# A change to a kernel

A Trainium2 kernel in Tile for eight cores. Each change is traced through the code before it is run; then its result is given, and at the end why.

## The inputs

From the reference program:

~~~python
kernel_name = 'mk_seq_postln_d1_jaxref_r4_6c9aba'
~~~

The reference program's inputs, by name, type and shape, before any split over the cores:

~~~text
L0_attn_x: bfloat16 [1, 4096, 256]
L0_attn_Wq: bfloat16 [256, 256]
L0_attn_bq: bfloat16 [256]
L0_attn_Wk: bfloat16 [256, 64]
L0_attn_bk: bfloat16 [64]
L0_attn_Wv: bfloat16 [256, 64]
L0_attn_bv: bfloat16 [64]
L0_attn_Wo: bfloat16 [256, 256]
L0_attn_bo: bfloat16 [256]
L0_ffn_W_r: bfloat16 [256, 256]
L0_ffn_W_k: bfloat16 [256, 256]
L0_ffn_W_v: bfloat16 [256, 256]
L0_ffn_mu_r: bfloat16 [256]
L0_ffn_mu_k: bfloat16 [256]
~~~

## The kernel

This version passes the check below.

~~~python
import itertools
from concourse import bass, mybir
from concourse.libnrt import PhysicalAddress, get_dma_mask_from_physical, logical_to_physical_core_id
from concourse.masks import make_identity
BF = mybir.dt.bfloat16
F32 = mybir.dt.float32
ACT = mybir.ActivationFunctionType
ALU = mybir.AluOpType
ENG = mybir.EngineType
NEG = -(2.0**100)
def input_shard_spec():
    return {}
def kernel(tc, ins, outs):
    nc = tc.nc
    x = ins["L0_attn_x"]
    out = outs[0]
    groups = [list(range(8))]
    with (
        tc.sbuf_pool(name="const", bufs=1) as cp,
        tc.sbuf_pool(name="work", bufs=2) as wp,
        tc.psum_pool(name="ps_s", bufs=2) as ps_s,
        tc.psum_pool(name="ps_o", bufs=1) as ps_o,
        tc.psum_pool(name="ps_a", bufs=3) as ps_a,
        tc.manual_schedule(engines={ENG.PE, ENG.Activation, ENG.DVE, ENG.Pool}),
    ):
        braw = cp.tile([1, 320], BF, name="braw")
        brow = cp.tile([128, 704], BF, name="brow")
        x_sb = cp.tile([128, 5, 256], BF, name="x_sb")
        wq = cp.tile([128, 2, 256], BF, name="wq")
        wk = cp.tile([128, 2, 64], BF, name="wk")
        wv = cp.tile([128, 2, 64], BF, name="wv")
        wo = cp.tile([128, 2, 256], BF, name="wo")
        wr = cp.tile([128, 2, 256], BF, name="wr")
        wkf = cp.tile([128, 2, 256], BF, name="wkf")
        wvf = cp.tile([128, 2, 256], BF, name="wvf")
        vm = cp.tile([16, 128], BF, name="vm")
        junk = cp.tile([128, 128], BF, name="junk")
        dummy = cp.tile([128, 1], F32, name="dummy")
        ident = cp.tile([128, 128], BF, name="ident")
        row0 = cp.tile([128, 128], BF, name="row0")
        nhalf = cp.tile([128, 1], F32, name="nhalf")
        gm = cp.tile([128, 4], F32, name="gm")
        mm = cp.tile([128, 64], BF, name="mm")
        mx = cp.tile([128, 64], BF, name="mx")
        lm = cp.tile([128, 2, 128], BF, name="lm")
        lx = cp.tile([128, 2, 128], BF, name="lx")
        tbl = cp.tile([128, 2, 8], F32, name="tbl")
        core = cp.tile([128, 2], F32, name="core")
        wk2 = cp.tile([128, 2, 4, 2, 16], BF, name="wk2")
        wq2 = cp.tile([128, 2, 2, 4, 32], BF, name="wq2")
        xT = cp.tile([128, 2, 640], BF, name="xT")
        kr = cp.tile([128, 640], BF, name="kr")
        k4 = cp.tile([128, 4, 640], BF, name="k4")
        qT = cp.tile([128, 2, 514], BF, name="qT")
        vv = cp.tile([128, 9, 4, 32], BF, name="vv")
        vx = cp.tile([128, 4, 2, 4, 32], BF, name="vx")
        starts = [0, 128, 256, 384, 512, 64, 192, 320, 448]
        muc = cp.tile([128, 8], F32, name="muc")
        rl = cp.tile([128, 5, 16], F32, name="rl")
        o_sb = cp.tile([128, 5, 256], BF, name="o_sb")
        zT = cp.tile([128, 2, 514], BF, name="zT")
        z_sb = cp.tile([128, 5, 256], BF, name="z_sb")
        mine = cp.tile([128, 4, 256], BF, name="mine")
        every = cp.tile([128, 7, 4, 256], BF, name="every")
        outv = out[0].rearrange("(r t p) f -> t p r f", r=8, t=4)
        def kxn(ap):
            return ap.rearrange("(o p) n -> p o n", p=128)
        def xrows(start, n):
            return x[0, bass.ds(start, n), :].rearrange("(t p) c -> p t c", p=128)
        pid = nc.sync.partition_id()
        nc.scalar.dma_start(wk[:], kxn(ins["L0_attn_Wk"][:, :]))
        nc.scalar.dma_start(wq[:], kxn(ins["L0_attn_Wq"][:, :]))
        nc.sync.dma_start(x_sb[:, 1:3, :], xrows(pid * 512, 256))
        nc.sync.dma_start(x_sb[:, 0:1, :], xrows((pid * 512 + 3968) % 4096, 128))
        nc.sync.dma_start(x_sb[:, 3:5, :], xrows(pid * 512 + 256, 256))
        nc.sync.dma_start(wv[:], kxn(ins["L0_attn_Wv"][:, :]))
        nc.sync.dma_start(wkf[:], kxn(ins["L0_ffn_W_k"][:, :]))
        for e in range(2):
            for jj in range(2):
                nc.sync.dma_start(wo[64 * jj : 64 * jj + 64, e, :],
                                  ins["L0_attn_Wo"].rearrange("(g j e d) n -> j e g d n", g=4, j=2, e=2)[jj, e])
        nc.sync.dma_start(wr[:], kxn(ins["L0_ffn_W_r"][:, :]))
        nc.sync.dma_start(wvf[:], kxn(ins["L0_ffn_W_v"][:, :]))
        nc.gpsimd.dma_start(braw[:, 0:256], ins["L0_attn_bq"][:].unsqueeze(0))
        nc.gpsimd.dma_start(braw[:, 256:320], ins["L0_attn_bk"][:].unsqueeze(0))
        nc.vector.memset(junk[:], 0.0)
        nc.scalar.activation(dummy[:], junk[:, 0:1], ACT.Exp)
        nc.vector.memset(ident[:], 0.0)
        nc.vector.memset(mm[:], 0.0)
        nc.gpsimd.affine_select(out=ident[:], in_=ident[:], compare_op=ALU.not_equal, fill=1.0,
                                base=0, pattern=[[-1, 128]], channel_multiplier=1)
        for hf in range(2):
            rows = slice(64 * hf, 64 * hf + 64)
            nc.gpsimd.affine_select(out=mm[rows, :], in_=mm[rows, :], compare_op=ALU.is_ge, fill=NEG,
                                    base=0, pattern=[[1, 64]], channel_multiplier=-1)
        nc.vector.memset(brow[:], 0.0)
        nc.vector.memset(row0[:], 0.0)
        nc.vector.memset(row0[0:1, :], 1.0)
        nc.vector.memset(lm[:], 0.0)
        nc.vector.memset(tbl[:], 0.0)
        nc.vector.memset(tbl[:, 0, 0:1], 1.0)
        nc.vector.memset(tbl[:, 1, 1:8], 1.0)
        nc.vector.memset(nhalf[:], -0.5)
        nc.vector.memset(vv[:, :, :, 16:32], 1.0)
        nc.vector.memset(vm[:], 0.0)
        nc.vector.memset(vx[0:64, :, 1], 0.0)
        nc.vector.memset(vx[64:128, :, 0], 0.0)
        for e in range(2):
            nc.vector.tensor_copy(wk2[:, :, :, e, :], wk[:].rearrange("p o (g d) -> p o g d", g=4))
        for o in range(2):
            nc.vector.tensor_copy(wq2[:, o].rearrange("p j g r -> p g j r"),
                                  wq[:, o, :].rearrange("p (g j r) -> p g j r", g=4, j=2))
        nc.vector.tensor_copy(brow[0:1, 256:384].rearrange("a (g e d) -> a g e d", g=4, e=2),
                              braw[:, 256:320].rearrange("a (g d) -> a g d", g=4).unsqueeze(2).to_broadcast([1, 4, 2, 16]))
        nc.vector.tensor_copy(brow[0:1, 0:256].rearrange("a (j g r) -> a g j r", j=2, g=4),
                              braw[:, 0:256].rearrange("a (g j r) -> a g j r", g=4, j=2))
        ppid = nc.gpsimd.partition_id()
        nc.gpsimd.tensor_copy(core[:], tbl[:, :, bass.ds(ppid, 1)].rearrange("p a b -> p (a b)"))
        nc.gpsimd.dma_start(brow[0:1, 384:448], ins["L0_attn_bv"][:].unsqueeze(0))
        nc.gpsimd.dma_start(vm[0:2, :], ins["L0_ffn_mu_r"][:].rearrange("(o p) -> o p", p=128))
        nc.gpsimd.dma_start(vm[2:4, :], ins["L0_ffn_mu_k"][:].rearrange("(o p) -> o p", p=128))
        nc.gpsimd.dma_start(brow[0:1, 448:704], ins["L0_attn_bo"][:].unsqueeze(0))
        def part(shape, dtype=F32):
            return ps_a.tile([128] + shape, dtype, name="part", tag="a")
        def masks():
            for hf in range(2):
                rows = slice(64 * hf, 64 * hf + 64)
                idr = ident[rows, 64 * hf : 64 * hf + 64]
                nc.vector.tensor_copy(lm[rows, :, 64:128], idr.unsqueeze(1).to_broadcast([64, 2, 64]))
                nc.vector.tensor_copy(lx[rows].rearrange("p a (b c) -> p (a b) c", b=2),
                                      idr.unsqueeze(1).to_broadcast([64, 4, 64]))
            nc.vector.tensor_reduce(gm[:], ident[:].rearrange("p (h i d) -> p i h d", h=2, i=4), axis=mybir.AxisListType.XY,
                                    op=ALU.add)
            nc.vector.tensor_scalar(mx[:], mm[:], -1.0, NEG, op0=ALU.mult, op1=ALU.add)
            for hf in range(2):
                nc.vector.memset(lm[64 * hf : 64 * hf + 1, :, 64:128], 0.0)
                nc.vector.memset(mm[64 * hf : 64 * hf + 1, :], NEG)
            for hf in range(2):
                row = slice(64 * hf, 64 * hf + 1)
                nc.gpsimd.tensor_copy(lm[row, 1, 0:64], core[row, 0:1].to_broadcast([1, 64]))
                nc.gpsimd.tensor_copy(lx[row, 1, :].rearrange("p (b c) -> p b c", b=2)[:, :, 1:64],
                                      core[row, 0:1].unsqueeze(1).to_broadcast([1, 2, 63]))
        warm_ps = ps_o.tile([128, 2, 256], F32, name="warm_ps", tag="o")
        xtp = ps_s.tile([128, 8, 2, 128], BF, name="xtp", tag="s")
        def warm(n):
            for i in range(n):
                nc.tensor.matmul(warm_ps[:, 0, :], lhsT=junk[:], rhs=junk[:, 0:1].to_broadcast([128, 256]), start=True, stop=True)
        def columns(dst, src, n):
            pc = part([16], BF)
            nc.tensor.transpose(pc[:], src[:], ident[0:16, 0:16])
            nc.vector.tensor_copy(dst, pc[:, 0:n])
        def copy(eng, dst, src):
            if eng == "v":
                nc.vector.tensor_copy(dst, src)
            else:
                nc.scalar.copy(dst, src)
        def xt(t):
            for o in range(2):
                nc.tensor.transpose(xtp[:, t, o, :], x_sb[:, t, 128 * o : 128 * o + 128], ident[:])
        def xt_copy(t0, t1, eng):
            for t in range(t0, t1):
                copy(eng, xT[:, :, 128 * t : 128 * t + 128], xtp[:, t])
        def kproj(t0, t1, eng):
            c0, c1 = 128 * t0, 128 * t1
            pk = part([256], F32)
            for o in range(2):
                nc.tensor.matmul(pk[:, 0 : c1 - c0], lhsT=wk2[:, o].rearrange("p g e d -> p (g e d)"),
                                 rhs=xT[:, o, c0:c1], start=(o == 0), stop=False)
            nc.tensor.matmul(pk[:, 0 : c1 - c0], lhsT=brow[:, 256:384], rhs=row0[:, 0:1].to_broadcast([128, c1 - c0]), start=False, stop=True)
            copy(eng, kr[:, c0:c1], pk[:, 0 : c1 - c0])
        def kmask(t0, t1, which=range(4)):
            c0, c1 = 128 * t0, 128 * t1
            for i in which:
                nc.vector.tensor_scalar(k4[:, i, c0:c1], kr[:, c0:c1], gm[:, i : i + 1], None, op0=ALU.mult)
        def qproj(t, eng):
            n = 1 if t == 0 else 128
            q0 = 127 if t == 0 else 128 * t
            d0 = 512 if t == 0 else q0 - 128
            pq = part([2, 128], F32)
            for jj in range(2):
                for o in range(2):
                    nc.tensor.matmul(pq[:, jj, 0:n], lhsT=wq2[:, o, jj].rearrange("p g r -> p (g r)"),
                                     rhs=xT[:, o, q0 : q0 + n], start=(jj == 0 and o == 0), stop=False, skip_group_check=True)
                nc.tensor.matmul(pq[:, jj, 0:n], lhsT=brow[:, 128 * jj : 128 * jj + 128],
                                 rhs=row0[:, 0:1].to_broadcast([128, n]), start=False, stop=(jj == 1), skip_group_check=True)
            copy(eng, qT[:, :, d0 : d0 + n], pq[:, :, 0:n])
        def vproj(w0, w1):
            pv = part([4, 64], F32)
            for w in range(w0, w1):
                for o in range(2):
                    nc.tensor.matmul(pv[:, w - w0, :], lhsT=xT[:, o, starts[w] : starts[w] + 128], rhs=wv[:, o, :],
                                     start=(w == w0 and o == 0), stop=False, skip_group_check=True)
            n = w1 - w0
            nc.tensor.matmul(pv[:, 0:n, :], lhsT=row0[:, 0:128], rhs=brow[:, 384:448].unsqueeze(1).to_broadcast([128, n, 64]),
                             start=False, stop=True, skip_group_check=True)
            nc.vector.tensor_copy(vv[:, w0:w1, :, 0:16], pv[:, 0:n, :].rearrange("p w (g d) -> p w g d", g=4))
            e1 = min(w1, 4)
            if w0 < e1:
                for par in range(2):
                    q = slice(64 * par, 64 * par + 64)
                    nc.gpsimd.tensor_copy(vx[q, w0:e1, par], vv[q, w0:e1])
        def head(v, jj):
            return 4 * (v // 2) + 2 * jj + v % 2
        probs = {}
        ids = itertools.count()
        pend = {}
        def scores(p, kind, fill_n=0):
            s = ps_s.tile([128, 1024], F32, name="s", tag="s")
            if kind == 2:
                l, m = lx[:, 1 if p == 0 else 0, :], mx
            else:
                l, m = lm[:, 1 if p + kind == 0 else 0, :], mm
            for hf in list(range(2)) * (fill_n + 1):
                rows = slice(64 * hf, 64 * hf + 64)
                nc.tensor.matmul(s[:, 512 * hf : 512 * hf + 512], lhsT=l[rows],
                                 rhs=m[rows, :].unsqueeze(1).to_broadcast([64, 8, 64]),
                                 start=True, stop=False, skip_group_check=True)
            for i in range(4):
                for hf in range(2):
                    rows = slice(64 * hf, 64 * hf + 64)
                    c = 512 * hf + 128 * i
                    for par in range(2) if kind == 2 else (kind,):
                        b = 2 * p + par
                        if kind == 2:
                            dst, k0, n = s[64 * par : 64 * par + 64, c : c + 128], 64 * b, 64
                        else:
                            dst, k0, n = s[:, c : c + 128], 64 + 64 * b, 128
                        nc.tensor.matmul(dst, lhsT=k4[rows, i, k0 : k0 + n], rhs=qT[rows, :, 64 * b : 64 * b + 64],
                                         start=False, stop=(i == 3), skip_group_check=True)
            pr = wp.tile([128, 1024], BF, name=f"p{kind}", tag=f"p{kind}")
            nc.scalar.activation(pr[:], s[:], ACT.Exp, scale=0.25)
            probs[p, kind] = pr
        def pcols(g):
            c = 512 * (g // 2) + 256 * (g % 2)
            return slice(c, c + 256)
        def values(p):
            po = ps_o.tile([128, 2, 256], F32, name="po", tag="o")
            probs["o"] = po
            for par in range(2):
                win = (5 + p) if par == 0 else p + 1
                for g in range(4):
                    nc.tensor.matmul(po[32 * g : 32 * g + 32, par, :], lhsT=vv[:, win, g, :],
                                     rhs=probs[p, par][:, pcols(g)], start=(par == 0), stop=False, skip_group_check=True)
                for g in range(4):
                    nc.tensor.matmul(po[32 * g : 32 * g + 32, par, :], lhsT=vx[:, p, par, g, :],
                                     rhs=probs[p, 2][:, pcols(g)], start=False, stop=(par == 1), skip_group_check=True)
        def values_out(t, eng):
            n = 1 if t == 0 else 64
            a = 1 if t == 0 else 2
            oT = cp.tile([128, 4, 2, 64], BF, name=f"oT{next(ids)}")
            copy(eng, oT[:, :, 0:a, 0:n].rearrange("p f a q -> p a f q"),
                 probs["o"][:, 0:a, 0 : 4 * n].rearrange("p a (f q) -> p a f q", f=4))
            pend["oT", t] = oT
        def normalize(t):
            n, oT = rows_of(t), pend["oT", t]
            pt = part([16, 32], BF)
            for f in range(4):
                nc.tensor.transpose(pt[0:n, 4 * f : 4 * f + 4, :].rearrange("p g d -> p (g d)"),
                                    oT[:, f].rearrange("p a q -> p (a q)")[:, 0:n], ident[:])
            nc.vector.reciprocal(rl[0:n, t, :], pt[0:n, :, 16])
            nc.vector.tensor_tensor(o_sb[0:n, t, :].rearrange("p (h d) -> p h d", h=16), pt[0:n, :, 0:16],
                                    rl[0:n, t, :].unsqueeze(2).to_broadcast([n, 16, 16]), op=ALU.mult)
        def scores_halo():
            s = ps_s.tile([128, 2, 512], F32, name="s", tag="s")
            for i in range(4):
                for hf in range(2):
                    rows = slice(64 * hf, 64 * hf + 64)
                    nc.tensor.matmul(s[:, hf, 2 * i : 2 * i + 2], lhsT=k4[rows, i, 0:128], rhs=qT[rows, :, 512:513],
                                     start=(i == 0), stop=(i == 3), skip_group_check=True)
            ph = wp.tile([128, 2, 8], BF, name="ph", tag="ph")
            nc.scalar.activation(ph[:], s[:, :, 0:8], ACT.Exp, scale=0.25)
            probs["halo"] = ph
        def values_halo():
            ph = probs["halo"]
            po = ps_o.tile([128, 2, 256], F32, name="po", tag="o")
            probs["o"] = po
            for g in range(4):
                c = 4 * (g % 2)
                nc.tensor.matmul(po[32 * g : 32 * g + 32, 0, 0:4], lhsT=vv[:, 0, g, :], rhs=ph[:, g // 2, c : c + 4],
                                 start=True, stop=True, skip_group_check=True)
        def layernorm(dst, src, n, eng="v"):
            st = cp.tile([128, 6], F32, name=f"st{next(ids)}")
            mv = cp.tile([128, 2], F32, name=f"mv{next(ids)}")
            ve = cp.tile([128, 2], F32, name=f"ve{next(ids)}")
            nc.vector.bn_stats(st[0:n, :], src)
            nc.vector.bn_aggr(mv[0:n, :], st[0:n, :])
            nc.vector.tensor_scalar(ve[0:n, 1:2], mv[0:n, 1:2], 1e-5, None, op0=ALU.add)
            nc.gpsimd.tensor_tensor(ve[0:n, 0:1], ve[0:n, 1:2], nhalf[0:n, :], op=ALU.pow)
            if eng == "v":
                return lambda: nc.vector.tensor_scalar(dst, src, mv[0:n, 0:1], ve[0:n, 0:1], op0=ALU.subtract,
                                                       op1=ALU.mult)
            nc.vector.scalar_tensor_tensor(ve[0:n, 1:2], mv[0:n, 0:1], -1.0, ve[0:n, 0:1], op0=ALU.mult, op1=ALU.mult)
            return lambda: nc.scalar.activation(dst, src, ACT.Identity, scale=ve[0:n, 0:1], bias=ve[0:n, 1:2])
        def rows_of(t):
            return 1 if t == 0 else 128
        def o_transpose(t, eng):
            n = rows_of(t)
            pt = part([2, 128], BF)
            for o in range(2):
                nc.tensor.transpose(pt[:, o, 0:n], o_sb[0:n, t, 128 * o : 128 * o + 128], ident[0:n, 0:n])
            oT = cp.tile([128, 2, 128], BF, name=f"oTn{next(ids)}")
            copy(eng, oT[:, :, 0:n], pt[:, :, 0:n])
            pend["oTn", t] = oT
        def project_out(t):
            n, oT = rows_of(t), pend["oTn", t]
            y = part([256])
            xs = slice(127, 128) if t == 0 else slice(0, 128)
            nc.tensor.matmul(y[0:n, :], lhsT=ident[:, xs], rhs=x_sb[:, t, :], start=True, stop=False)
            nc.tensor.matmul(y[0:n, :], lhsT=row0[:, 0:n], rhs=brow[:, 448:704], start=False, stop=False)
            for o in range(2):
                nc.tensor.matmul(y[0:n, :], lhsT=oT[:, o, 0:n], rhs=wo[:, o, :], start=False, stop=(o == 1))
            pend["z", t] = layernorm(z_sb[0:n, t, :], y[0:n, :], n)
        def z_apply(t):
            pend["z", t]()
        def z_transpose(t):
            n = rows_of(t)
            pz = part([2, 128], BF)
            for o in range(2):
                nc.tensor.transpose(pz[:, o, 0:n], z_sb[0:n, t, 128 * o : 128 * o + 128], ident[0:n, 0:n])
            if t == 0:
                nc.vector.tensor_scalar(zT[:, :, 0:1], pz[:, :, 0:1], core[:, 1:2], None, op0=ALU.mult)
            else:
                nc.vector.tensor_copy(zT[:, :, 128 * t - 127 : 128 * t + 1], pz[:])
        wT = {}
        def ffn_weight(name, eng):
            w = {"r": wr, "k": wkf, "v": wvf}[name]
            pw = part([2, 256], BF)
            for co in range(2):
                for do in range(2):
                    nc.tensor.transpose(pw[:, co, 128 * do : 128 * do + 128],
                                        w[:, do, 128 * co : 128 * co + 128], ident[:])
            wt = cp.tile([128, 2, 256], BF, name=f"w{name}T")
            if name == "v":
                if eng == "v":
                    nc.vector.tensor_scalar(wt[:], pw[:], 0.5, None, op0=ALU.mult)
                else:
                    nc.scalar.activation(wt[:], pw[:], ACT.Copy, scale=0.5)
            else:
                copy(eng, wt[:], pw[:])
            wT[name] = wt
        def ffn_scale(name, s, eng):
            ws = cp.tile([128, 2, 256], BF, name=f"w{name}T{s}")
            for co in range(2):
                c = 4 * s + (0 if name == "r" else 2) + co
                eng.tensor_scalar(ws[:, co, :], wT[name][:, co, :], muc[:, c : c + 1], None, op0=ALU.mult)
            wT[name, s] = ws
        def zs(t, s, o):
            c = 128 * t - 127 - s
            return zT[:, o, c : c + 128]
        def ffn_k(t):
            pk = part([2, 128], F32)
            for m in range(2):
                for s in range(2):
                    for o in range(2):
                        nc.tensor.matmul(pk[:, m, :], lhsT=wT["k", s][:, o, 128 * m : 128 * m + 128], rhs=zs(t, s, o),
                                         start=(m == 0 and s == 0 and o == 0), stop=(m == 1 and s == 1 and o == 1),
                                         skip_group_check=True)
            kl = cp.tile([128, 2, 128], BF, name=f"kl{next(ids)}")
            nc.scalar.activation(kl[:], pk[:], ACT.Relu)
            ka = cp.tile([128, 2, 128], BF, name=f"ka{next(ids)}")
            nc.vector.tensor_tensor(ka[:], kl[:], kl[:], op=ALU.mult)
            pend["ka", t] = ka
        def ffn_r(t):
            pr = part([256], F32)
            for s in range(2):
                for o in range(2):
                    nc.tensor.matmul(pr[:], lhsT=zs(t, s, o), rhs=wT["r", s][:, o, :],
                                     start=(s == 0 and o == 0), stop=(s == 1 and o == 1))
            th = cp.tile([128, 256], F32, name=f"th{next(ids)}")
            nc.scalar.activation(th[:], pr[:], ACT.Tanh, scale=0.5)
            pend["th", t] = th
        def ffn_v(t):
            ka = pend["ka", t]
            pv = part([256], F32)
            for m in range(2):
                nc.tensor.matmul(pv[:], lhsT=ka[:, m, :], rhs=wT["v"][:, m, :], start=(m == 0), stop=(m == 1))
            gt = cp.tile([128, 256], F32, name=f"gt{next(ids)}")
            nc.vector.scalar_tensor_tensor(gt[:], pend["th", t][:], 1.0, pv[:], op0=ALU.add, op1=ALU.mult)
            u = cp.tile([128, 256], F32, name=f"u{next(ids)}")
            (nc.gpsimd if t < 4 else nc.vector).tensor_tensor(u[:], gt[:], z_sb[:, t, :], op=ALU.add)
            pend["out", t] = layernorm(mine[:, t - 1, :], u[:], 128)
        def out_apply(t):
            pend["out", t]()
        def send(cc, t):
            for arm in tc.SwitchCoreId([ENG.Pool, ENG.SP], n=256):
                rank = arm.logical % 8
                if rank:
                    dst = logical_to_physical_core_id(arm.logical - rank, arm.node_id_4, trn_type="TRN2")
                    pa = PhysicalAddress.from_phys(dst, node_id=arm.node_id_4)
                    cc.remote_dma(every[:, rank - 1, t, :], mine[:, t, :], remote_sem=cc.sems[t], pid=pa.pnc,
                                  routing_id=pa.rid, dma_engine_mask=get_dma_mask_from_physical(arm.pa.phys, dst))
                else:
                    if t == 0:
                        cc.wait_entry_barrier(synchronizes=[every[:]])
                    inc = 0
                    for r in range(1, 8):
                        src = logical_to_physical_core_id(arm.logical + r, arm.node_id_4, trn_type="TRN2")
                        inc += bin(get_dma_mask_from_physical(src, arm.pa.phys)).count("1")
                    cc.wait_inc(cc.sems[t], inc, acquire=[every[:, :, t, :]])
                    nc.sync.dma_start(outv[t][:, 0, :], mine[:, t, :])
                    nc.sync.dma_start(outv[t][:, 1:8, :], every[:, :, t, :])
        warm(15)
        xt(1)
        xt_copy(1, 2, "v")
        xt(0)
        warm(1)
        xt_copy(0, 1, "s")
        masks()
        warm(2)
        xt(2)
        xt(3)
        xt(4)
        kproj(0, 2, "s")
        qproj(1, "v")
        kmask(0, 2)
        xt_copy(2, 3, "s")
        xt_copy(3, 4, "s")
        xt_copy(4, 5, "s")
        warm(4)
        scores(0, 0)
        kproj(2, 4, "v")
        qproj(2, "v")
        kmask(2, 4)
        scores(0, 1)
        vproj(0, 2)
        vproj(5, 6)
        scores(0, 2)
        columns(muc[:, 0:4], vm, 4)
        nc.vector.tensor_scalar(muc[:, 4:8], muc[:, 0:4], -1.0, 1.0, op0=ALU.mult, op1=ALU.add)
        ffn_weight("r", "v")
        scores(1, 0)
        values(0)
        values_out(1, "v")
        qproj(0, "v")
        ffn_scale("r", 0, nc.gpsimd)
        vproj(2, 3)
        vproj(6, 7)
        normalize(1)
        scores(1, 1)
        kproj(4, 5, "v")
        qproj(3, "v")
        kmask(4, 5)
        o_transpose(1, "s")
        scores(1, 2)
        project_out(1)
        vproj(3, 5)
        vproj(7, 9)
        ffn_scale("r", 1, nc.vector)
        scores(2, 0)
        values(1)
        values_out(2, "v")
        z_apply(1)
        scores_halo()
        qproj(4, "v")
        normalize(2)
        scores(2, 1)
        z_transpose(1)
        values_halo()
        values_out(0, "s")
        ffn_weight("k", "v")
        o_transpose(2, "s")
        normalize(0)
        scores(2, 2)
        project_out(2)
        ffn_scale("k", 0, nc.vector)
        o_transpose(0, "s")
        scores(3, 0)
        values(2)
        values_out(3, "v")
        project_out(0)
        ffn_scale("k", 1, nc.vector)
        z_apply(2)
        normalize(3)
        scores(3, 1)
        z_transpose(2)
        ffn_weight("v", "s")
        z_apply(0)
        o_transpose(3, "s")
        scores(3, 2)
        z_transpose(0)
        project_out(3)
        ffn_k(2)
        ffn_k(1)
        values(3)
        values_out(4, "v")
        ffn_r(1)
        ffn_v(1)
        normalize(4)
        z_apply(3)
        ffn_r(2)
        o_transpose(4, "s")
        z_transpose(3)
        with tc.collective(replica_groups=groups, shared_outs=[every[:]], sems=4) as cc:
            ffn_v(2)
            project_out(4)
            out_apply(1)
            send(cc, 0)
            ffn_k(3)
            ffn_r(3)
            z_apply(4)
            out_apply(2)
            ffn_v(3)
            send(cc, 1)
            z_transpose(4)
            ffn_k(4)
            ffn_r(4)
            out_apply(3)
            ffn_v(4)
            send(cc, 2)
            out_apply(4)
            send(cc, 3)
~~~

## The check

Each version is built for the chip and then run in the instruction-level simulator with its race detector on. The run must end, and the outputs must be finite and agree with the reference within bounds. A version can fail by a data race, a semaphore race, a deadlock, NaN or inf, wrong values, a read of memory that it has not written, or a refusal by the build. The simulator fills memory that was never written with NaN and refuses most reads of bytes that still belong to an earlier tile. Tile gives a tile its slot at its first write; tiles of one tag take their slots in the order in which the code first writes them, while other ready work may be reordered; a deadlock over slots is found when the kernel is built.

## Change 1, to the kernel above

~~~diff
--- before.py
+++ after.py
@@ -24,15 +24,19 @@
         tc.manual_schedule(engines={ENG.PE, ENG.Activation, ENG.DVE, ENG.Pool}),
     ):
         braw = cp.tile([1, 320], BF, name="braw")
-        brow = cp.tile([128, 704], BF, name="brow")
+        brow = cp.tile([128, 384], BF, name="brow")
         x_sb = cp.tile([128, 5, 256], BF, name="x_sb")
         wq = cp.tile([128, 2, 256], BF, name="wq")
         wk = cp.tile([128, 2, 64], BF, name="wk")
         wv = cp.tile([128, 2, 64], BF, name="wv")
         wo = cp.tile([128, 2, 256], BF, name="wo")
-        wr = cp.tile([128, 2, 256], BF, name="wr")
-        wkf = cp.tile([128, 2, 256], BF, name="wkf")
-        wvf = cp.tile([128, 2, 256], BF, name="wvf")
+        wrT = cp.tile([128, 2, 256], BF, name="wrT")
+        wkT = cp.tile([128, 2, 256], BF, name="wkT")
+        wvT = cp.tile([128, 2, 256], BF, name="wvT")
+        bv = cp.tile([128, 64], BF, name="bv")
+        bo = cp.tile([128, 256], BF, name="bo")
+        xb = cp.tile([128, 5, 256], F32, name="xb")
+        cols = cp.tile([128, 3], F32, name="cols")
         vm = cp.tile([16, 128], BF, name="vm")
         junk = cp.tile([128, 128], BF, name="junk")
         dummy = cp.tile([128, 1], F32, name="dummy")
@@ -70,17 +74,20 @@
         pid = nc.sync.partition_id()
         nc.scalar.dma_start(wk[:], kxn(ins["L0_attn_Wk"][:, :]))
         nc.scalar.dma_start(wq[:], kxn(ins["L0_attn_Wq"][:, :]))
-        nc.sync.dma_start(x_sb[:, 1:3, :], xrows(pid * 512, 256))
-        nc.sync.dma_start(x_sb[:, 0:1, :], xrows((pid * 512 + 3968) % 4096, 128))
-        nc.sync.dma_start(x_sb[:, 3:5, :], xrows(pid * 512 + 256, 256))
-        nc.sync.dma_start(wv[:], kxn(ins["L0_attn_Wv"][:, :]))
-        nc.sync.dma_start(wkf[:], kxn(ins["L0_ffn_W_k"][:, :]))
+        nc.sync.dma_start_transpose(xT[:, :, 128:384], x[0, bass.ds(pid * 512, 256), :])
+        nc.sync.dma_start_transpose(xT[:, :, 0:128], x[0, bass.ds((pid * 512 + 3968) % 4096, 128), :])
+        nc.sync.dma_start_transpose(xT[:, :, 384:640], x[0, bass.ds(pid * 512 + 256, 256), :])
+        nc.scalar.dma_start(wv[:], kxn(ins["L0_attn_Wv"][:, :]))
+        nc.scalar.dma_start(bv[:], ins["L0_attn_bv"][:].partition_broadcast(128))
+        nc.sync.dma_start(x_sb[:, 1:5, :], xrows(pid * 512, 512))
+        nc.sync.dma_start(x_sb[0:1, 0, :], x[0, bass.ds((pid * 512 + 4095) % 4096, 1), :])
         for e in range(2):
             for jj in range(2):
                 nc.sync.dma_start(wo[64 * jj : 64 * jj + 64, e, :],
                                   ins["L0_attn_Wo"].rearrange("(g j e d) n -> j e g d n", g=4, j=2, e=2)[jj, e])
-        nc.sync.dma_start(wr[:], kxn(ins["L0_ffn_W_r"][:, :]))
-        nc.sync.dma_start(wvf[:], kxn(ins["L0_ffn_W_v"][:, :]))
+        nc.sync.dma_start_transpose(wkT[:], ins["L0_ffn_W_k"][:, :])
+        nc.sync.dma_start_transpose(wrT[:], ins["L0_ffn_W_r"][:, :])
+        nc.sync.dma_start_transpose(wvT[:], ins["L0_ffn_W_v"][:, :])
         nc.gpsimd.dma_start(braw[:, 0:256], ins["L0_attn_bq"][:].unsqueeze(0))
         nc.gpsimd.dma_start(braw[:, 256:320], ins["L0_attn_bk"][:].unsqueeze(0))
         nc.vector.memset(junk[:], 0.0)
@@ -116,10 +123,9 @@
                               braw[:, 0:256].rearrange("a (g j r) -> a g j r", g=4, j=2))
         ppid = nc.gpsimd.partition_id()
         nc.gpsimd.tensor_copy(core[:], tbl[:, :, bass.ds(ppid, 1)].rearrange("p a b -> p (a b)"))
-        nc.gpsimd.dma_start(brow[0:1, 384:448], ins["L0_attn_bv"][:].unsqueeze(0))
+        nc.gpsimd.dma_start(bo[:], ins["L0_attn_bo"][:].partition_broadcast(128))
         nc.gpsimd.dma_start(vm[0:2, :], ins["L0_ffn_mu_r"][:].rearrange("(o p) -> o p", p=128))
         nc.gpsimd.dma_start(vm[2:4, :], ins["L0_ffn_mu_k"][:].rearrange("(o p) -> o p", p=128))
-        nc.gpsimd.dma_start(brow[0:1, 448:704], ins["L0_attn_bo"][:].unsqueeze(0))
         def part(shape, dtype=F32):
             return ps_a.tile([128] + shape, dtype, name="part", tag="a")
         def masks():
@@ -141,7 +147,7 @@
                 nc.gpsimd.tensor_copy(lx[row, 1, :].rearrange("p (b c) -> p b c", b=2)[:, :, 1:64],
                                       core[row, 0:1].unsqueeze(1).to_broadcast([1, 2, 63]))
         warm_ps = ps_o.tile([128, 2, 256], F32, name="warm_ps", tag="o")
-        xtp = ps_s.tile([128, 8, 2, 128], BF, name="xtp", tag="s")
+        warm_ps = ps_o.tile([128, 2, 256], F32, name="warm_ps", tag="o")
         def warm(n):
             for i in range(n):
                 nc.tensor.matmul(warm_ps[:, 0, :], lhsT=junk[:], rhs=junk[:, 0:1].to_broadcast([128, 256]), start=True, stop=True)
@@ -154,24 +160,24 @@
                 nc.vector.tensor_copy(dst, src)
             else:
                 nc.scalar.copy(dst, src)
-        def xt(t):
-            for o in range(2):
-                nc.tensor.transpose(xtp[:, t, o, :], x_sb[:, t, 128 * o : 128 * o + 128], ident[:])
-        def xt_copy(t0, t1, eng):
-            for t in range(t0, t1):
-                copy(eng, xT[:, :, 128 * t : 128 * t + 128], xtp[:, t])
         def kproj(t0, t1, eng):
             c0, c1 = 128 * t0, 128 * t1
             pk = part([256], F32)
             for o in range(2):
                 nc.tensor.matmul(pk[:, 0 : c1 - c0], lhsT=wk2[:, o].rearrange("p g e d -> p (g e d)"),
-                                 rhs=xT[:, o, c0:c1], start=(o == 0), stop=False)
-            nc.tensor.matmul(pk[:, 0 : c1 - c0], lhsT=brow[:, 256:384], rhs=row0[:, 0:1].to_broadcast([128, c1 - c0]), start=False, stop=True)
+                                 rhs=xT[:, o, c0:c1], start=(o == 0), stop=(o == 1))
             copy(eng, kr[:, c0:c1], pk[:, 0 : c1 - c0])
+        def bias_columns():
+            pc = part([3])
+            for i in range(3):
+                nc.tensor.matmul(pc[:, i : i + 1], lhsT=brow[:, 128 * i : 128 * i + 128], rhs=row0[:, 0:1],
+                                 start=(i == 0), stop=(i == 2), skip_group_check=True)
+            nc.vector.tensor_copy(cols[:], pc[:])
         def kmask(t0, t1, which=range(4)):
             c0, c1 = 128 * t0, 128 * t1
             for i in which:
-                nc.vector.tensor_scalar(k4[:, i, c0:c1], kr[:, c0:c1], gm[:, i : i + 1], None, op0=ALU.mult)
+                nc.vector.tensor_scalar(k4[:, i, c0:c1], kr[:, c0:c1], cols[:, 2:3], gm[:, i : i + 1], op0=ALU.add,
+                                        op1=ALU.mult)
         def qproj(t, eng):
             n = 1 if t == 0 else 128
             q0 = 127 if t == 0 else 128 * t
@@ -180,20 +186,23 @@
             for jj in range(2):
                 for o in range(2):
                     nc.tensor.matmul(pq[:, jj, 0:n], lhsT=wq2[:, o, jj].rearrange("p g r -> p (g r)"),
-                                     rhs=xT[:, o, q0 : q0 + n], start=(jj == 0 and o == 0), stop=False, skip_group_check=True)
-                nc.tensor.matmul(pq[:, jj, 0:n], lhsT=brow[:, 128 * jj : 128 * jj + 128],
-                                 rhs=row0[:, 0:1].to_broadcast([128, n]), start=False, stop=(jj == 1), skip_group_check=True)
-            copy(eng, qT[:, :, d0 : d0 + n], pq[:, :, 0:n])
+                                     rhs=xT[:, o, q0 : q0 + n], start=(jj == 0 and o == 0), stop=(jj == 1 and o == 1),
+                                     skip_group_check=True)
+            for jj in range(2):
+                if eng == "v":
+                    nc.vector.tensor_scalar(qT[:, jj, d0 : d0 + n], pq[:, jj, 0:n], cols[:, jj : jj + 1], None, op0=ALU.add)
+                else:
+                    nc.scalar.activation(qT[:, jj, d0 : d0 + n], pq[:, jj, 0:n], ACT.Identity, bias=cols[:, jj : jj + 1])
         def vproj(w0, w1):
             pv = part([4, 64], F32)
             for w in range(w0, w1):
                 for o in range(2):
                     nc.tensor.matmul(pv[:, w - w0, :], lhsT=xT[:, o, starts[w] : starts[w] + 128], rhs=wv[:, o, :],
-                                     start=(w == w0 and o == 0), stop=False, skip_group_check=True)
+                                     start=(w == w0 and o == 0), stop=(w == w1 - 1 and o == 1), skip_group_check=True)
             n = w1 - w0
-            nc.tensor.matmul(pv[:, 0:n, :], lhsT=row0[:, 0:128], rhs=brow[:, 384:448].unsqueeze(1).to_broadcast([128, n, 64]),
-                             start=False, stop=True, skip_group_check=True)
-            nc.vector.tensor_copy(vv[:, w0:w1, :, 0:16], pv[:, 0:n, :].rearrange("p w (g d) -> p w g d", g=4))
+            nc.vector.tensor_tensor(vv[:, w0:w1, :, 0:16], pv[:, 0:n, :].rearrange("p w (g d) -> p w g d", g=4),
+                                    bv[:].rearrange("p (g d) -> p g d", g=4).unsqueeze(1).to_broadcast([128, n, 4, 16]),
+                                    op=ALU.add)
             e1 = min(w1, 4)
             if w0 < e1:
                 for par in range(2):
@@ -210,11 +219,14 @@
                 l, m = lx[:, 1 if p == 0 else 0, :], mx
             else:
                 l, m = lm[:, 1 if p + kind == 0 else 0, :], mm
-            for hf in list(range(2)) * (fill_n + 1):
-                rows = slice(64 * hf, 64 * hf + 64)
-                nc.tensor.matmul(s[:, 512 * hf : 512 * hf + 512], lhsT=l[rows],
-                                 rhs=m[rows, :].unsqueeze(1).to_broadcast([64, 8, 64]),
-                                 start=True, stop=False, skip_group_check=True)
+            for _ in range(fill_n + 1):
+                for hf in range(2):
+                    rows = slice(64 * hf, 64 * hf + 64)
+                    for par in range(2) if kind == 2 else (None,):
+                        c = slice(0, 128) if par is None else slice(64 * par, 64 * par + 64)
+                        nc.tensor.matmul(s[c, 512 * hf : 512 * hf + 512], lhsT=l[rows, c],
+                                         rhs=m[rows, :].unsqueeze(1).to_broadcast([64, 8, 64]),
+                                         start=True, stop=False, skip_group_check=True)
             for i in range(4):
                 for hf in range(2):
                     rows = slice(64 * hf, 64 * hf + 64)
@@ -304,12 +316,14 @@
         def project_out(t):
             n, oT = rows_of(t), pend["oTn", t]
             y = part([256])
-            xs = slice(127, 128) if t == 0 else slice(0, 128)
-            nc.tensor.matmul(y[0:n, :], lhsT=ident[:, xs], rhs=x_sb[:, t, :], start=True, stop=False)
-            nc.tensor.matmul(y[0:n, :], lhsT=row0[:, 0:n], rhs=brow[:, 448:704], start=False, stop=False)
             for o in range(2):
-                nc.tensor.matmul(y[0:n, :], lhsT=oT[:, o, 0:n], rhs=wo[:, o, :], start=False, stop=(o == 1))
-            pend["z", t] = layernorm(z_sb[0:n, t, :], y[0:n, :], n)
+                nc.tensor.matmul(y[0:n, :], lhsT=oT[:, o, 0:n], rhs=wo[:, o, :], start=(o == 0), stop=(o == 1))
+            ys = cp.tile([128, 256], F32, name=f"ys{t}")
+            nc.vector.tensor_tensor(ys[0:n, :], y[0:n, :], xb[0:n, t, :], op=ALU.add)
+            pend["z", t] = layernorm(z_sb[0:n, t, :], ys[0:n, :], n)
+        def residual(t):
+            n = rows_of(t)
+            nc.gpsimd.tensor_tensor(xb[0:n, t, :], x_sb[0:n, t, :], bo[0:n, :], op=ALU.add)
         def z_apply(t):
             pend["z", t]()
         def z_transpose(t):
@@ -320,29 +334,13 @@
             if t == 0:
                 nc.vector.tensor_scalar(zT[:, :, 0:1], pz[:, :, 0:1], core[:, 1:2], None, op0=ALU.mult)
             else:
-                nc.vector.tensor_copy(zT[:, :, 128 * t - 127 : 128 * t + 1], pz[:])
+                nc.scalar.copy(zT[:, :, 128 * t - 127 : 128 * t + 1], pz[:])
         wT = {}
-        def ffn_weight(name, eng):
-            w = {"r": wr, "k": wkf, "v": wvf}[name]
-            pw = part([2, 256], BF)
-            for co in range(2):
-                for do in range(2):
-                    nc.tensor.transpose(pw[:, co, 128 * do : 128 * do + 128],
-                                        w[:, do, 128 * co : 128 * co + 128], ident[:])
-            wt = cp.tile([128, 2, 256], BF, name=f"w{name}T")
-            if name == "v":
-                if eng == "v":
-                    nc.vector.tensor_scalar(wt[:], pw[:], 0.5, None, op0=ALU.mult)
-                else:
-                    nc.scalar.activation(wt[:], pw[:], ACT.Copy, scale=0.5)
-            else:
-                copy(eng, wt[:], pw[:])
-            wT[name] = wt
         def ffn_scale(name, s, eng):
             ws = cp.tile([128, 2, 256], BF, name=f"w{name}T{s}")
             for co in range(2):
                 c = 4 * s + (0 if name == "r" else 2) + co
-                eng.tensor_scalar(ws[:, co, :], wT[name][:, co, :], muc[:, c : c + 1], None, op0=ALU.mult)
+                eng.tensor_scalar(ws[:, co, :], (wrT if name == "r" else wkT)[:, co, :], muc[:, c : c + 1], None, op0=ALU.mult)
             wT[name, s] = ws
         def zs(t, s, o):
             c = 128 * t - 127 - s
@@ -356,7 +354,7 @@
                                          start=(m == 0 and s == 0 and o == 0), stop=(m == 1 and s == 1 and o == 1),
                                          skip_group_check=True)
             kl = cp.tile([128, 2, 128], BF, name=f"kl{next(ids)}")
-            nc.scalar.activation(kl[:], pk[:], ACT.Relu)
+            nc.scalar.activation(kl[:], pk[:], ACT.Relu, scale=0.5**0.5)
             ka = cp.tile([128, 2, 128], BF, name=f"ka{next(ids)}")
             nc.vector.tensor_tensor(ka[:], kl[:], kl[:], op=ALU.mult)
             pend["ka", t] = ka
@@ -373,7 +371,7 @@
             ka = pend["ka", t]
             pv = part([256], F32)
             for m in range(2):
-                nc.tensor.matmul(pv[:], lhsT=ka[:, m, :], rhs=wT["v"][:, m, :], start=(m == 0), stop=(m == 1))
+                nc.tensor.matmul(pv[:], lhsT=ka[:, m, :], rhs=wvT[:, m, :], start=(m == 0), stop=(m == 1))
             gt = cp.tile([128, 256], F32, name=f"gt{next(ids)}")
             nc.vector.scalar_tensor_tensor(gt[:], pend["th", t][:], 1.0, pv[:], op0=ALU.add, op1=ALU.mult)
             u = cp.tile([128, 256], F32, name=f"u{next(ids)}")
@@ -400,98 +398,86 @@
                     nc.sync.dma_start(outv[t][:, 0, :], mine[:, t, :])
                     nc.sync.dma_start(outv[t][:, 1:8, :], every[:, :, t, :])
         warm(15)
-        xt(1)
-        xt_copy(1, 2, "v")
-        xt(0)
-        warm(1)
-        xt_copy(0, 1, "s")
+        bias_columns()
+        kproj(1, 3, "v")
+        qproj(1, "s")
+        warm(3)
+        kmask(1, 3)
         masks()
-        warm(2)
-        xt(2)
-        xt(3)
-        xt(4)
-        kproj(0, 2, "s")
-        qproj(1, "v")
-        kmask(0, 2)
-        xt_copy(2, 3, "s")
-        xt_copy(3, 4, "s")
-        xt_copy(4, 5, "s")
-        warm(4)
+        scores(0, 1)
+        kproj(0, 1, "v")
+        vproj(1, 2)
+        kmask(0, 1)
         scores(0, 0)
-        kproj(2, 4, "v")
         qproj(2, "v")
-        kmask(2, 4)
-        scores(0, 1)
-        vproj(0, 2)
+        vproj(0, 1)
         vproj(5, 6)
         scores(0, 2)
         columns(muc[:, 0:4], vm, 4)
         nc.vector.tensor_scalar(muc[:, 4:8], muc[:, 0:4], -1.0, 1.0, op0=ALU.mult, op1=ALU.add)
-        ffn_weight("r", "v")
+        for t in range(5):
+            residual(t)
+        scores(1, 1)
+        values(0)
+        values_out(1, "s")
+        vproj(2, 3)
+        kproj(3, 5, "v")
+        normalize(1)
         scores(1, 0)
-        values(0)
-        values_out(1, "v")
         qproj(0, "v")
-        ffn_scale("r", 0, nc.gpsimd)
-        vproj(2, 3)
-        vproj(6, 7)
-        normalize(1)
-        scores(1, 1)
-        kproj(4, 5, "v")
         qproj(3, "v")
-        kmask(4, 5)
+        kmask(3, 5)
         o_transpose(1, "s")
         scores(1, 2)
         project_out(1)
+        vproj(6, 9)
         vproj(3, 5)
-        vproj(7, 9)
-        ffn_scale("r", 1, nc.vector)
-        scores(2, 0)
+        ffn_scale("k", 0, nc.vector)
+        scores(2, 1)
         values(1)
-        values_out(2, "v")
+        values_out(2, "s")
         z_apply(1)
         scores_halo()
         qproj(4, "v")
         normalize(2)
-        scores(2, 1)
+        ffn_scale("k", 1, nc.vector)
+        scores(2, 0)
         z_transpose(1)
         values_halo()
         values_out(0, "s")
-        ffn_weight("k", "v")
         o_transpose(2, "s")
         normalize(0)
+        ffn_scale("r", 0, nc.vector)
         scores(2, 2)
         project_out(2)
-        ffn_scale("k", 0, nc.vector)
         o_transpose(0, "s")
-        scores(3, 0)
+        ffn_scale("r", 1, nc.vector)
+        scores(3, 1)
         values(2)
-        values_out(3, "v")
+        values_out(3, "s")
         project_out(0)
-        ffn_scale("k", 1, nc.vector)
         z_apply(2)
         normalize(3)
-        scores(3, 1)
-        z_transpose(2)
-        ffn_weight("v", "s")
+        scores(3, 0)
         z_apply(0)
         o_transpose(3, "s")
+        z_transpose(2)
         scores(3, 2)
         z_transpose(0)
         project_out(3)
+        ffn_k(1)
         ffn_k(2)
-        ffn_k(1)
+        ffn_r(1)
         values(3)
-        values_out(4, "v")
-        ffn_r(1)
+        values_out(4, "s")
         ffn_v(1)
+        ffn_r(2)
         normalize(4)
         z_apply(3)
-        ffn_r(2)
+        ffn_v(2)
         o_transpose(4, "s")
         z_transpose(3)
         with tc.collective(replica_groups=groups, shared_outs=[every[:]], sems=4) as cc:
-            ffn_v(2)
             project_out(4)
             out_apply(1)
             send(cc, 0)
~~~

### Trace

1. Hunks in order.
- Tiles: `brow` shrinks to 384 columns. `wr`, `wkf`, `wvf` give way to `wrT`, `wkT`, `wvT`. New tiles are `bv`, `bo`, `xb` and `cols`.
- Loads: `xT` and the three ffn weights now come by `dma_start_transpose` on SP. `x_sb[0:1, 0, :]` gets a single row. `bv` and `bo` arrive partition-broadcast.
- `warm_ps` is named twice on tag "o"; `xtp`, `xt` and `xt_copy` go.
- `kproj`, `qproj` and `vproj` lose their bias matmuls. `bias_columns` fills `cols`; `kmask` adds `cols[:, 2:3]` and multiplies by `gm`.
- `scores` splits its mask matmul by halves for kind 2.
- `project_out` adds `xb` on DVE; `residual` fills `xb` on Pool.
- `ffn_weight` goes, and the 0.5 moves into the Relu scale. `z_transpose` copies on ScalarE.
- The call sequence at the bottom is reordered.

2. Tiles and space. `brow[:, 384:...]` had readers in `vproj` and `project_out`, and both are removed. The remaining `brow` readers are `bias_columns` at 0:128, 128:256 and 256:384, inside 384. The added SBUF is a few KiB per partition plus five `ys` tiles of 1 KiB, far from the limit.

3. Transposed loads. `xT[:, :, 128:384]` takes x rows pid*512 to +256, so columns 128..383 are tiles 1 and 2. Columns 0:128 take the 128 rows before and 384:640 the last 256. Together they cover 640 columns. The dtype is two-byte, the destination is SBUF, and the row counts of 128 and 256 are multiples of 16. The Trainium skill warns that transposes in flight on two streams corrupt each other; all six here are issued from SP, so there is one stream. Whether `[128, 2, n]` is the layout the builder produces for a 256-column source is not in the printed lines.

4. `x_sb` row 0. Only partition 0 of `x_sb[:, 0, :]` is written. Does anything read the other rows? The old reader `rhs=x_sb[:, t, :]` is gone. `residual(0)` uses `n = 1`, so it reads row 0 only. Row (pid*512+4095)%4096 is the halo row that `ident[:, 127:128]` used to select. That agrees.

5. Double `warm_ps`. The first handle is never written, so it takes no slot, and the second takes the single "o" slot at `warm(15)`. `values(0)` writes `po` only after the last warm call, so there is no circular wait.

6. `cols`. `bias_columns()` uses three start/stop columns of one bank: the first with start, then columns 1 and 2 without, whose bits were cleared by the first, so they overwrite. `brow` and `row0` are set earlier in the code. `cols` is written before `qproj(1, "s")` and before `kmask`. That operand is safe.

7. `kmask(1, 3)`, the first trip. The code is now
`nc.vector.tensor_scalar(k4[:, i, c0:c1], kr[:, c0:c1], cols[:, 2:3], gm[:, i : i + 1], op0=ALU.add, op1=ALU.mult)`.
With i = 0 it writes `k4[:, 0, 128:384]`. `kr[:, 128:384]` comes from `kproj(1, 3, "v")`, a 256-column product in one `part`. Both scalars are fp32 `[128, 1]`, so the shared dtype rule holds. Who writes `gm`?

8. The writers of `gm` are searched for. `gm = cp.tile([128, 4], F32, name="gm")` only declares it. No memset in the setup block names it; those name `junk`, `ident`, `mm`, `brow`, `row0`, `lm`, `tbl`, `nhalf`, `vv`, `vm` and `vx`. The sole writer is inside `masks()`: `nc.vector.tensor_reduce(gm[:], ident[:].rearrange(...), ...)`. The diff leaves that body alone.

9. Order of the calls. Before the change, `masks()` preceded `kmask(0, 2)`. After it the sequence is `warm(15)`, `bias_columns()`, `kproj(1, 3, "v")`, `qproj(1, "s")`, `warm(3)`, `kmask(1, 3)`, `masks()`. So four DVE instructions read `gm[:, 0:1]` to `gm[:, 3:4]` before its first write in the code. Could scheduling repair it? `manual_schedule` includes ENG.DVE, so code order stands on that engine. Dependencies are tracked from code order too, so the later reduce becomes a write after a read, which pins it behind the four reads. `gm` has at that point neither a slot from a write nor data. No schedule fills it first.

10. Consequence. All of `k4[:, i, 128:384]` would be multiplied by never-written words, NaN in the simulator, and `scores(0, 1)` reads `k4[rows, i, 128:256]` at once. The later `kmask(0, 1)` and `kmask(3, 5)` come after `masks()` and do not rewrite columns 128:384.

11. Remaining call order, window by window. `scores(0, 0)` uses k 64:192, covered after `kmask(0, 1)`. `scores(1, 1)` uses k 256:384 and q 192:256, after `qproj(2)`. `scores(2, 1)` uses k 384:512, after `kmask(3, 5)`. `values(0)` needs windows 5 and 1 and `vx` 0; `vproj(0, 1)`, `(1, 2)` and `(5, 6)` precede it. `values(1)` needs windows 6 and 2, and `values(2)` 7 and 3, all projected by then. These close.

12. Mask matmuls for kind 2. Each `s[c, 512*hf : ...]` with start covers 64 partitions, two quadrants, so the second `par` does not clear the first one's bits. `l[rows, c]` supplies 64 columns and the output 64 rows. Consistent.

13. Scale. Relu(a·√0.5) squared gives 0.5·relu(a)², replacing the 0.5 once folded into the v weight. The `ffn_scale` calls follow both `columns` and the `muc[:, 4:8]` write. `residual` uses Pool with SBUF operands only, all before `project_out(1)`.

14. Weighing. The unwritten read of `gm` by `kmask(1, 3)` is certain on every schedule and comes near the start, before any output. The NaN in `k4` and the scores only follows from it. The transpose layout in step 3 is a lesser, unseen doubt. The forecast is a failure by a read of memory that nothing has written, at the first `kmask` instruction.

Verdict before the run: it reads memory that it has not written, or goes out of bounds (chance of passing: 4 in 100).

### Result

The version read memory that it had not written, or went out of bounds.

~~~text
concourse.bass_interp.WorkerFailure: Worker process crashed during simulation: 1 (exit code 1), 2 (exit code 1), 3 (exit code 1), 4 (exit code 1), 5 (exit code 1), 6 (exit code 1), 7 (exit code 1), 8 (exit code 1)
Worker 1 raised RuntimeError: Attempt to read data for sbuf tensor gm_131 (id: 26) accessed memory that's uninitialized
(The other workers' errors are in this exception's `raised`, and on stderr.)
~~~

## Trying a fix

Steps 8 to 10 found it: `gm_131` is the tile `gm`, read by `kmask(1, 3)` before `masks()`, its only writer, on workers 1 to 8 alike. The repair must put the `tensor_reduce` first; swapping the two calls does so, and later `kmask` calls already follow.

~~~diff
--- before.py
+++ after.py
@@ -403,6 +403,6 @@
         qproj(1, "s")
         warm(3)
+        masks()
         kmask(1, 3)
-        masks()
         scores(0, 1)
         kproj(0, 1, "v")
~~~

`masks()` now writes `gm` before all three `kmask` calls, and still precedes `scores(0, 1)`, which needs `lm` and `mm`. It needs only `ident`, `mm`, `lm` and `core`, set earlier, so no circular wait arises; no tile or space is added. What the fault could have hidden is a wrong layout from the transposed loads or a later ordering slip. The windows recounted in step 11 hold, so a pass is likely. Chance of passing: 85 in 100.

The patched version passed the check.

The run confirms that calling `masks()` before `kmask(1, 3)` removes the refused read and that nothing it hid fails the check; the patched version was not run on a chip. The patch cures the fault. It gives up running those four DVE instructions ahead of the mask work. Moving only the `tensor_reduce` would also do. "on workers 1 to 8 alike" is unproven: eight crashed, but only Worker 1's error is printed.

## Why change 1 failed

The deciding rule, that a read of unwritten memory is refused, comes from the check's description; the order comes from the code. Before the change the same reduce was protected only by order: `masks()` came before `kmask(0, 2)`.

A chip would be harmed too (not run): `k4[:, :, 128:384]` would hold products with leftover SBUF contents, the later `kmask(0, 1)` and `kmask(3, 5)` do not rewrite those columns, and `scores(0, 1)` uses 128 of them.

The trace in hindsight. The forecast was right, and steps 8 and 9 decided it.

Step 10 is right that "`scores(0, 1)` reads `k4[rows, i, 128:256]`": with p = 0 and kind = 1, b = 1, so k0 = 64 + 64 = 128 and n = 128, giving 128:256.

Step 3 left the `dma_start_transpose` layout open; the patched version keeps those loads and passes, so that doubt is settled for the simulator only.

To carry over. When a change reorders calls of helper functions, list for each helper every tile it reads, including small scalar operands such as `gm`, and check that a write of those bytes comes earlier in the code, whether in the setup block or in a helper called before. Dependencies follow code order, so a scheduler does not move a later first write ahead of the read.
